# A change to a kernel

A Trainium2 kernel in Tile for eight cores. Each change is traced through the code before it is run; then its result is given, and at the end why.

## The inputs

From the reference program:

~~~python
kernel_name = 'mk_seq_preln_d1_jaxref_r4_fa48b6'
_drawn_inputs = setup_float32
def setup_float32(seed: int=0):
    np.random.seed(seed)
    _w = jnp.asarray
    def _L0_attn_setup():
        import jax, jax.numpy as jnp
        import numpy as np
        H = 16
        W = 128
        NEG = -1000000000.0
        key = jax.random.key(0)
        k1, k2 = jax.random.split(key)
        x = jax.random.normal(k1, (4, 1024, 256), dtype=jnp.float32)
        w_qkv = jax.random.normal(k2, (256, 768), dtype=jnp.float32) * 0.02
        return {'x': x, 'w_qkv': w_qkv}
    _L0_attn_in = _L0_attn_setup()
    def _L0_ffn_setup():
        import jax, jax.numpy as jnp
        import numpy as np
        ALPHA = 1.702
        LIMIT = 7.0
        K = 2
        key = jax.random.key(0)
        ks = jax.random.split(key, 4)
        B, S, H, E, I = (1, 256, 256, 8, 256)
        return {'hidden_states': jax.random.normal(ks[0], (B, S, H), jnp.float32), 'router_weight': jax.random.normal(ks[1], (E, H), jnp.float32), 'router_bias': jnp.zeros((E,), jnp.float32), 'gate_up_proj': jax.random.normal(ks[2], (E, H, 2 * I), jnp.float32) * 0.02, 'gate_up_bias': jnp.zeros((E, 2 * I), jnp.float32), 'down_proj': jax.random.normal(ks[3], (E, I, H), jnp.float32) * 0.02, 'down_bias': jnp.zeros((E, H), jnp.float32)}
    _L0_ffn_in = _L0_ffn_setup()
    _d = {'L0_attn_x': _L0_attn_in['x'], 'L0_attn_w_qkv': _L0_attn_in['w_qkv'], 'L0_ffn_router_weight': _L0_ffn_in['router_weight'], 'L0_ffn_router_bias': _L0_ffn_in['router_bias'], 'L0_ffn_gate_up_proj': _L0_ffn_in['gate_up_proj'], 'L0_ffn_gate_up_bias': _L0_ffn_in['gate_up_bias'], 'L0_ffn_down_proj': _L0_ffn_in['down_proj'], 'L0_ffn_down_bias': _L0_ffn_in['down_bias']}
    _x0 = _d['L0_attn_x']
    _d['L0_attn_x'] = jax.random.normal(jax.random.fold_in(jax.random.key(0), 1), (32, 512, 256), dtype=_x0.dtype)
    del _x0
    return _d
def setup_float32(seed=0):
    import zlib
    import numpy as np
    out = dict(_drawn_inputs(seed))
    spreads = {'L0_ffn_router_bias': (0.0, 2.0),
     'L0_ffn_gate_up_bias': (0.0, 0.439),
     'L0_ffn_down_bias': (0.0, 0.1)}
    factors = {'L0_attn_w_qkv': 2.871}
    for name, (base, spread) in spreads.items():
        noise = np.random.default_rng([zlib.crc32(name.encode()), seed]).standard_normal(out[name].shape)
        drawn = base * np.exp(spread * noise) if base else spread * noise
        out[name] = jnp.asarray(drawn.astype(out[name].dtype))
    for name, factor in factors.items():
        out[name] = (out[name] * factor).astype(out[name].dtype)
    return out
def setup_inputs():
    return {k: jnp.asarray(v).astype(jnp.bfloat16) for k, v in setup_float32(0).items()}
~~~

## The kernel

This version passes the check below.

~~~python
import math
import ml_dtypes
import numpy as np
from concourse import bass, mybir
from concourse.libnrt import PhysicalAddress
from concourse.replica_groups import get_dma_mask_from_physical, logical_to_physical_core_id
BF = mybir.dt.bfloat16
FP16 = mybir.dt.float16
F32 = mybir.dt.float32
I32 = mybir.dt.int32
U32 = mybir.dt.uint32
U16 = mybir.dt.uint16
ACT = mybir.ActivationFunctionType
OP = mybir.AluOpType
AX = mybir.AxisListType
POOL = mybir.EngineType.Pool
NSEQ = 4
L = 512
NT = L // 128
D = 256
H = 16
NE = 8
BLOCKS = [[0], [1], [2], [3]]
NB = len(BLOCKS)
TS = 128
GT = 4
MAXB = max(len(b) for b in BLOCKS)
EPS = 1e-5
ALPHA = 1.702
LIMIT = 7.0
def input_shard_spec():
    return {}
def _consts():
    p = np.arange(128)
    row2 = np.zeros((128, 128))
    row2[0] = 2
    spread = np.zeros((128, 8, 128))
    for c in range(8):
        spread[c * 16 + p % 16, c, p] = 1
    groups = {
        "b": (np.float32, {
            "ident": np.eye(128),
            "upper": p[:, None] < p[None, :],
            "ones": np.ones((128, 128)),
            "row2": row2,
            "iota": np.tile(p, (128, 1)),
            "iota8": np.tile(np.arange(8), (128, 1)),
        }),
        "h": (np.float32, {"spread": spread.reshape(128, 1024)}),
        "f": (np.float32, {
            "par": np.stack([(p // 16) % 2 == 0, (p // 16) % 2 == 1], 1),
            "iota8f": np.tile(np.arange(8), (128, 1)),
            "tstart": np.tile(np.arange(2 * MAXB * NT + NE - 1) * TS, (128, 1)),
            "tok2": 2 * (np.arange(MAXB * NT)[None, :] * 128 + p[:, None]),
        }),
    }
    res = {}
    for g, (_, c) in groups.items():
        off, o = {}, 0
        for k, v in c.items():
            off[k] = (o, v.shape[1])
            o += v.shape[1]
        res[g] = off, np.ascontiguousarray(np.concatenate([np.asarray(v, np.float32) for v in c.values()], 1))
    return res
def _phys(logical):
    return PhysicalAddress.from_phys(logical_to_physical_core_id(logical))
def kernel(tc, ins, outs):
    from contextlib import ExitStack
    nc = tc.nc
    x_in, w_in = ins["L0_attn_x"], ins["L0_attn_w_qkv"]
    rw_in, rb_in = ins["L0_ffn_router_weight"], ins["L0_ffn_router_bias"]
    gu_in, gub_in = ins["L0_ffn_gate_up_proj"], ins["L0_ffn_gate_up_bias"]
    dn_in, dnb_in = ins["L0_ffn_down_proj"], ins["L0_ffn_down_bias"]
    out = outs[0]
    es = ExitStack()
    with es:
        P = lambda name, bufs=1: es.enter_context(tc.sbuf_pool(name=name, bufs=bufs))
        cpool = P("consts")
        pers = P("pers")
        seqp = P("seq", 2)
        expp = P("exp", 15)
        small = P("small", 4)
        moe = P("moe", 3)
        blk = P("blk", 1)
        ps_m = es.enter_context(tc.psum_pool(name="ps_m", bufs=3))
        es_att = ExitStack()
        ps_sc = es_att.enter_context(tc.psum_pool(name="ps_sc", bufs=2))
        ps_av = es_att.enter_context(tc.psum_pool(name="ps_av", bufs=1))
        ps_pg = [ps_m, "m"]
        pid = nc.sync.partition_id()
        xs = [pers.tile([128, NT, D], BF, name=f"x{s}") for s in range(NSEQ)]
        def load_x(s):
            nc.sync.dma_start(
                out=xs[s][:],
                in_=x_in[bass.ds(pid * NSEQ + s, 1)].rearrange("o (t p) d -> p (o t) d", p=128),
            )
        load_x(0)
        cst = {}
        tables = _consts()
        def load_consts(g, dt, np_dt):
            off, table = tables[g]
            src = nc.inline_tensor(table.astype(np_dt))
            t = cpool.tile([128, table.shape[1]], dt, name=f"c_{g}")
            nc.scalar.dma_start(out=t[:], in_=src[:, :])
            for k, (o, n) in off.items():
                cst[k] = t[:, o : o + n]
        load_consts("b", BF, ml_dtypes.bfloat16)
        load_consts("f", F32, np.float32)
        wqkv = cpool.tile([128, 2, 768], BF, name="wqkv")
        nc.scalar.dma_start(out=wqkv[:], in_=w_in[:, :].rearrange("(k p) f -> p k f", p=128))
        ident, par, upper, ones, row2 = (cst[k] for k in ("ident", "par", "upper", "ones", "row2"))
        mhalf = cpool.tile([128, NT, 1], F32, name="mhalf")
        nc.gpsimd.memset(mhalf[:], -0.5)
        for s in range(1, NSEQ):
            load_x(s)
        vaug = [pers.tile([128, H, 17], BF, name=f"vaug{i}") for i in range(NSEQ * NT)]
        wgu = cpool.tile([128, NE, 2, 512], BF, name="wgu")
        wdn = cpool.tile([128, NE, 2, D], BF, name="wdn")
        dnb = cpool.tile([128, NE, D], BF, name="dnb")
        rwT = cpool.tile([128, 2, NE], BF, name="rwT")
        def load_router():
            rw = cpool.tile([128, D], BF, name="rw")
            nc.gpsimd.memset(rw[:], 0.0)
            nc.sync.dma_start(out=rw[0:NE], in_=rw_in[:, :])
            rlast = cpool.tile([128, 1], F32, name="rlast")
            nc.vector.tensor_copy(out=rlast[:], in_=rw[:, 255:256])
            nc.vector.tensor_scalar(out=rw[:], in0=rw[:], scalar1=rlast[:], scalar2=None, op0=OP.subtract)
            nc.sync.dma_start(out=rw[0:NE, 255:256], in_=rb_in[:].rearrange("(e o) -> e o", o=1))
            pt = ps_m.tile([128, 2, 128], BF, name="pt_rw", tag="m")
            for k in range(2):
                nc.tensor.transpose(pt[:, k], rw[:, k * 128 : (k + 1) * 128], ident)
            nc.vector.tensor_copy(out=rwT[:], in_=pt[:, :, 0:NE])
        def load_experts():
            load_consts("h", FP16, np.float16)
            nc.sync.dma_start(out=wgu[:], in_=gu_in[:, :, :].rearrange("e (k p) f -> p e k f", p=128))
            nc.sync.dma_start(out=wdn[:], in_=dn_in[:, :, :].rearrange("e (k p) f -> p e k f", p=128))
            gub = cpool.tile([NE, 512], BF, name="gub")
            nc.sync.dma_start(out=gub[:], in_=gub_in[:, :])
            nc.gpsimd.tensor_scalar(out=gub[:, 256:512], in0=gub[:, 256:512], scalar1=1.0, scalar2=None, op0=OP.add)
            for e in range(NE):
                wlast = moe.tile([128, 1, 512], BF, name="wlast")
                nc.sync.dma_start(out=wlast[:], in_=gu_in[e : e + 1, 255:256, :].rearrange("e o f -> o e f").to_broadcast([128, 1, 512]))
                nc.gpsimd.tensor_tensor(
                    out=wgu[:, e], in0=wgu[:, e], in1=wlast[:].to_broadcast([128, 2, 512]), op=OP.subtract
                )
            nc.sync.dma_start(out=wgu[127:128, :, 1, :], in_=gub[:])
            nc.gpsimd.memset(dnb[:], 0.0)
            nc.sync.dma_start(out=dnb[0:1], in_=dnb_in[:, :].rearrange("(o e) f -> o e f", o=1))
        x1 = xs
        x2T = [pers.tile([128, len(q) * L, 2], BF, name=f"x2T{b}") for b, q in enumerate(BLOCKS)]
        recs = pers.tile([128, NSEQ * NT, H], F32, name="recs")
        logits = [blk.tile([128, len(q) * NT, NE], F32, name=f"logits{b}") for b, q in enumerate(BLOCKS)]
        obuf = xs
        stage = [nc.dram_tensor(f"stage{s}", [128, 7, NT, D], BF)[:, :, :, :] for s in range(2)]
        stage += [pers.tile([128, 7, NT, D], BF, name=f"stage{s}") for s in range(2, NSEQ)]
        def layernorm(src, dst):
            st = small.tile([128, NT, 6], F32, name="st")
            mv = small.tile([128, NT, 2], F32, name="mv")
            for t in range(NT):
                nc.vector.bn_stats(out=st[:, t], in_=src[:, t])
            for t in range(NT):
                nc.vector.bn_aggr(out=mv[:, t], in_=st[:, t])
            rs = small.tile([128, NT, 1], F32, name="rs")
            ve = small.tile([128, NT, 1], F32, name="ve")
            nc.vector.tensor_scalar(out=ve[:], in0=mv[:, :, 1:2], scalar1=EPS, scalar2=None, op0=OP.add)
            nc.gpsimd.tensor_tensor(out=rs[:], in0=ve[:], in1=mhalf[:], op=OP.pow)
            for t in range(NT):
                nc.vector.tensor_scalar(
                    out=dst[:, t], in0=src[:, t], scalar1=mv[:, t, 0:1], scalar2=rs[:, t],
                    op0=OP.subtract, op1=OP.mult,
                )
        pre = {}
        def pre_attn(s):
            xh = seqp.tile([128, NT, D], BF, name="xh")
            layernorm(xs[s], xh)
            pt = ps_m.tile([128, 2, L], BF, name="pt", tag="m")
            for k in range(2):
                for t in range(NT):
                    nc.tensor.transpose(pt[:, k, t * 128 : (t + 1) * 128], xh[:, t, k * 128 : (k + 1) * 128], ident)
            xT = seqp.tile([128, 2, L], BF, name="xT")
            nc.vector.tensor_copy(out=xT[:], in_=pt[:])
            kT = seqp.tile([128, 2, L], BF, name="kT")
            qe = seqp.tile([128, 2, 2, L], BF, name="qe")
            for f in range(2):
                pk = ps_m.tile([128, L], F32, name="pk", tag="m")
                for k in range(2):
                    nc.tensor.matmul(pk[:], wqkv[:, k, 256 + f * 128 : 256 + (f + 1) * 128], xT[:, k], start=k == 0, stop=k == 1)
                nc.vector.tensor_copy(out=kT[:, f], in_=pk[:])
                pq = ps_m.tile([128, L], F32, name="pq", tag="m")
                for k in range(2):
                    nc.tensor.matmul(pq[:], wqkv[:, k, f * 128 : (f + 1) * 128], xT[:, k], start=k == 0, stop=k == 1)
                for r in range(2):
                    nc.vector.tensor_scalar(out=qe[:, f, r], in0=pq[:], scalar1=par[:, r : r + 1], scalar2=None, op0=OP.mult)
            for t in range(NT):
                nc.gpsimd.memset(vaug[s * NT + t][:, :, 16:17], 1.0)
                pv = ps_m.tile([128, D], F32, name="pv", tag="m")
                for k in range(2):
                    nc.tensor.matmul(pv[:], xT[:, k, t * 128 : (t + 1) * 128], wqkv[:, k, 512:768], start=k == 0, stop=k == 1)
                nc.vector.tensor_copy(
                    out=vaug[s * NT + t][:, :, 0:16], in_=pv[:].rearrange("p (h e) -> p h e", h=H)
                )
            pre[s] = (kT, qe)
        def q_range(kb):
            return max(kb - 1, 0), min(kb + 2, NT)
        def attn(s):
            kT, qe = pre.pop(s)
            ex = {}
            pa = {}
            def av(n, f, r):
                if (f, r) == (0, 0):
                    pa[n] = ps_av.tile([128, H, 17], F32, name="pa")
                kbs = [kb for kb in range(NT) if abs(kb - n) <= 1]
                for j in range(4):
                    h = f * 8 + 2 * j + r
                    for i, kb in enumerate(kbs):
                        c = (n - q_range(kb)[0]) * 128
                        nc.tensor.matmul(
                            pa[n][:, h, :], ex[kb, f, r][:, j, c : c + 128], vaug[s * NT + kb][:, h, :],
                            start=i == 0, stop=i == len(kbs) - 1,
                        )
                if (f, r) == (1, 1):
                    g = s * NT + n
                    nc.vector.reciprocal(out=recs[:, g, :], in_=pa[n][:, :, 16])
                    at = small.tile([128, H, 16], BF, name="at")
                    nc.vector.tensor_tensor(
                        out=at[:], in0=pa[n][:, :, 0:16], in1=recs[:, g, :].unsqueeze(2).to_broadcast([128, H, 16]), op=OP.mult
                    )
                    nc.vector.tensor_tensor(
                        out=x1[s][:, n], in0=xs[s][:, n], in1=at[:].rearrange("p h e -> p (h e)"), op=OP.add
                    )
            def scores(kb, f, r):
                a, b = q_range(kb)
                n = (b - a) * 128
                et = expp.tile([128, 4, 384], BF, name="et")
                ex[kb, f, r] = et
                for jp in range(2):
                    sc = ps_sc.tile([128, 2, 512], F32, name="sc")
                    for i in range(2):
                        j = jp * 2 + i
                        nc.tensor.matmul(
                            sc[:, i, 0:n], kT[32 * j : 32 * j + 32, f, kb * 128 : (kb + 1) * 128],
                            qe[32 * j : 32 * j + 32, f, r, a * 128 : b * 128], start=True, stop=True,
                        )
                    nc.scalar.activation(
                        out=et[:, jp * 2 : jp * 2 + 2, 0:n], in_=sc[:, :, 0:n], func=ACT.Exp, scale=0.25
                    )
            todo = []
            for kb in range(NT):
                for f in range(2):
                    for r in range(2):
                        with tc.high_priority():
                            scores(kb, f, r)
                        if todo:
                            av(*todo.pop(0))
                        if kb > 0:
                            todo.append((kb - 1, f, r))
                        yield
            todo += [(NT - 1, f, r) for f in range(2) for r in range(2)]
            for one in todo:
                av(*one)
        def post(s):
            b, sb = next((b, q.index(s)) for b, q in enumerate(BLOCKS) if s in q)
            xh = seqp.tile([128, NT, D], BF, name="xh")
            layernorm(x1[s], xh)
            nc.gpsimd.memset(xh[:, :, 255:256], 1.0)
            pt = ps_m.tile([128, 2, L], BF, name="pt", tag="m")
            for k in range(2):
                for t in range(NT):
                    nc.tensor.transpose(pt[:, k, t * 128 : (t + 1) * 128], xh[:, t, k * 128 : (k + 1) * 128], ident)
            nc.vector.tensor_copy(
                out=x2T[b][:, sb * L : (sb + 1) * L, :], in_=pt[:].rearrange("p k t -> p t k")
            )
            pl = ps_m.tile([128, NT, NE], F32, name="pl", tag="m")
            for t in range(NT):
                for k in range(2):
                    o = sb * L + t * 128
                    nc.tensor.matmul(pl[:, t, :], x2T[b][:, o : o + 128, k], rwT[:, k, :], start=k == 0, stop=k == 1)
            nc.vector.tensor_copy(out=logits[b][:, sb * NT : (sb + 1) * NT, :], in_=pl[:])
        V = nc.vector
        def sizes(b):
            ntb = len(BLOCKS[b]) * NT
            ntiles = 2 * ntb * 128 // TS + NE - 1
            return ntb, ntiles, -(-ntiles // GT) * GT
        def route(b):
            NTB, NTILES, NTILES_G = sizes(b)
            lg = logits[b]
            vals = blk.tile([128, NTB, 8], F32, name=f"vals{b}")
            idx = blk.tile([128, NTB, 8], U32, name=f"idx{b}")
            for t in range(NTB):
                V.max(out=vals[:, t], in_=lg[:, t])
                V.max_index(out=idx[:, t], in_max=vals[:, t], in_values=lg[:, t])
            ev = blk.tile([128, NTB, 8], F32, name=f"ev{b}")
            V.tensor_tensor(out=ev[:], in0=vals[:], in1=vals[:, :, 0:1].to_broadcast([128, NTB, 8]), op=OP.subtract)
            nc.scalar.activation(out=ev[:], in_=ev[:], func=ACT.Exp)
            sm = blk.tile([128, NTB], F32, name=f"sm{b}")
            V.reduce_sum(out=sm[:], in_=ev[:], axis=AX.X)
            V.reciprocal(out=sm[:], in_=sm[:])
            pw = blk.tile([128, 2, NTB], F32, name=f"pw{b}")
            V.scalar_tensor_tensor(
                out=pw[:].rearrange("p k t -> p t k"), in0=ev[:, :, 0:2], scalar=0.5, in1=sm[:].unsqueeze(2).to_broadcast([128, NTB, 2]),
                op0=OP.mult, op1=OP.mult,
            )
            m12 = blk.tile([128, 2, NTB, NE], F32, name=f"m12{b}")
            for k in range(2):
                V.tensor_tensor(
                    out=m12[:, k], in0=idx[:, :, k : k + 1].to_broadcast([128, NTB, NE]),
                    in1=cst["iota8f"].unsqueeze(1).to_broadcast([128, NTB, NE]), op=OP.is_equal,
                )
            mm = blk.tile([128, NTB, NE], BF, name=f"mm{b}")
            V.tensor_tensor(out=mm[:], in0=m12[:, 0], in1=m12[:, 1], op=OP.add)
            pr = ps_m.tile([128, NTB + 1, NE], F32, name="pr", tag="m")
            nc.tensor.matmul(pr[:, 0:NTB, :], upper, mm[:], start=True, stop=False, skip_group_check=True)
            for i in range(NTB):
                nc.tensor.matmul(
                    pr[:, i + 1 :, :], ones, mm[:, i : i + 1, :].to_broadcast([128, NTB - i, NE]),
                    start=False, stop=i == NTB - 1, skip_group_check=True,
                )
            ci = blk.tile([128, NE], I32, name=f"ci{b}")
            V.tensor_scalar(out=ci[:], in0=pr[:, NTB, :], scalar1=float(TS - 1), scalar2=None, op0=OP.add)
            sh = int(math.log2(TS))
            V.tensor_scalar(out=ci[:], in0=ci[:], scalar1=sh, scalar2=sh, op0=OP.arith_shift_right, op1=OP.logical_shift_left)
            cf = blk.tile([128, NE], F32, name=f"cf{b}")
            V.tensor_copy(out=cf[:], in_=ci[:])
            end = blk.tile([128, NE], F32, name=f"end{b}")
            zero8 = blk.tile([128, NE], F32, name=f"zero8{b}")
            nc.gpsimd.memset(zero8[:], 0.0)
            V.tensor_tensor_scan(out=end[:], data0=cf[:], data1=zero8[:], initial=0.0, op0=OP.add, op1=OP.add)
            beg = blk.tile([128, NE], F32, name=f"beg{b}")
            V.tensor_tensor(out=beg[:], in0=end[:], in1=cf[:], op=OP.subtract)
            rk = blk.tile([128, NTB, NE], F32, name=f"rk{b}")
            V.tensor_tensor(out=rk[:], in0=pr[:, 0:NTB, :], in1=beg[:].unsqueeze(1).to_broadcast([128, NTB, NE]), op=OP.add)
            sl = blk.tile([128, 2, NTB, NE], F32, name=f"sl{b}")
            for k in range(2):
                V.tensor_tensor(out=sl[:, k], in0=m12[:, k], in1=rk[:], op=OP.mult)
            slot = blk.tile([128, 2 * NTB], F32, name=f"slot{b}")
            V.reduce_sum(out=slot[:], in_=sl[:].rearrange("p k t e -> p (k t) e"), axis=AX.X)
            cmp = blk.tile([1, NTILES, NE], F32, name=f"cmp{b}")
            V.tensor_tensor(
                out=cmp[:], in0=cst["tstart"][0:1, 0:NTILES].unsqueeze(2).to_broadcast([1, NTILES, NE]),
                in1=end[0:1, :].unsqueeze(1).to_broadcast([1, NTILES, NE]), op=OP.is_ge,
            )
            te = blk.tile([1, NTILES], F32, name=f"te{b}")
            V.reduce_sum(out=te[:], in_=cmp[:], axis=AX.X)
            tei = blk.tile([1, NTILES], I32, name=f"tei{b}")
            V.tensor_scalar(out=tei[:], in0=te[:], scalar1=float(NE - 1), scalar2=None, op0=OP.min)
            sloti = blk.tile([128, 2 * NTB], I32, name=f"sloti{b}")
            V.tensor_copy(out=sloti[:], in_=slot[:])
            rt = blk.tile([128, 2, 2 * NTB], I32, name=f"rt{b}")
            V.tensor_scalar(out=rt[:, 0], in0=sloti[:], scalar1=TS - 1, scalar2=None, op0=OP.bitwise_and)
            V.tensor_scalar(out=rt[:, 1], in0=sloti[:], scalar1=sh, scalar2=None, op0=OP.arith_shift_right)
            rtf = blk.tile([128, 2, 2 * NTB], BF, name=f"rtf{b}")
            V.tensor_copy(out=rtf[:], in_=rt[:])
            ohr = blk.tile([128, 2 * NTB, TS], FP16, name=f"ohr{b}")
            V.tensor_tensor(
                out=ohr[:], in0=rtf[:, 0].unsqueeze(2).to_broadcast([128, 2 * NTB, TS]),
                in1=cst["iota"].unsqueeze(1).to_broadcast([128, 2 * NTB, TS]), op=OP.is_equal,
            )
            oht = blk.tile([128, 2 * NTB, NTILES_G], FP16, name=f"oht{b}")
            V.tensor_tensor(
                out=oht[:], in0=rtf[:, 1].unsqueeze(2).to_broadcast([128, 2 * NTB, NTILES_G]),
                in1=cst["iota"][:, 0:NTILES_G].unsqueeze(1).to_broadcast([128, 2 * NTB, NTILES_G]), op=OP.is_equal,
            )
            rhs = blk.tile([128, 2 * NTB, 2, NTILES_G], FP16, name=f"rhs{b}")
            V.tensor_tensor(
                out=rhs[:, :, 0].rearrange("p (k t) n -> p k t n", k=2), in0=oht[:].rearrange("p (k t) n -> p k t n", k=2),
                in1=cst["tok2"][:, 0:NTB].unsqueeze(1).unsqueeze(3).to_broadcast([128, 2, NTB, NTILES_G]), op=OP.mult,
            )
            V.tensor_tensor(
                out=rhs[:, :, 1], in0=oht[:],
                in1=pw[:].rearrange("p k t -> p (k t)").unsqueeze(2).to_broadcast([128, 2 * NTB, NTILES_G]), op=OP.mult,
            )
            pi = ps_m.tile([128, 2, NTILES_G], F32, name="pi", tag="m")
            for q in range(2 * NTB):
                nc.tensor.matmul(pi[:], ohr[:, q], rhs[:, q], start=q == 0, stop=q == 2 * NTB - 1)
            tokh = blk.tile([128, NTILES_G], FP16, name=f"tokh{b}")
            V.tensor_copy(out=tokh[:], in_=pi[:, 0])
            pslot = blk.tile([128, NTILES_G], F32, name=f"pslot{b}")
            V.tensor_copy(out=pslot[:], in_=pi[:, 1])
            pgi = ps_m.tile([128, 8, NTILES_G], F32, name="pgi", tag="m")
            for c in range(8):
                nc.tensor.matmul(pgi[:, c], cst["spread"][:, c * 128 : (c + 1) * 128], tokh[:], start=True, stop=True)
            gi = blk.tile([128, NTILES_G * TS // 16], U16, name=f"gi{b}")
            V.tensor_copy(out=gi[:].rearrange("p (t c) -> p c t", c=8), in_=pgi[:])
            return tei, sloti, pslot, gi
        def experts(b, r):
            tei, sloti, pslot, gi = r
            NTB, NTILES, NTILES_G = sizes(b)
            yd = nc.dram_tensor(f"y_slots{b}", [NTILES * TS, D], BF)
            wg = wgu[:].rearrange("p e k f -> p (e k f)")
            wd = wdn[:].rearrange("p e k f -> p (e k f)")
            bd = dnb[:].rearrange("p e f -> p (e f)")
            xg = {}
            def gate_up(j):
                g, gj = divmod(j, GT)
                if gj == 0:
                    xg[g] = moe.tile([128, GT * TS, 2], BF, name="xg")
                    nc.gpsimd.indirect_copy(
                        out=xg[g][:], data=x2T[b][:],
                        idxs=gi[:, g * GT * TS // 16 : (g + 1) * GT * TS // 16], i_know_this_is_slow=True,
                    )
                e = nc.tensor.value_load(tei[0:1, j : j + 1], min_val=0, max_val=NE - 1)
                pg = ps_pg[0].tile([128, 4, TS], F32, name="pg", tag=ps_pg[1])
                for c in range(4):
                    for k in range(2):
                        nc.tensor.matmul(
                            pg[:, c], wg[:, bass.ds(e * 1024 + (k * 512 + c * 128), 128)],
                            xg[g][:, gj * TS : (gj + 1) * TS, k], start=k == 0, stop=k == 1,
                        )
                gate, up = pg[:, 0:2].rearrange("p c t -> p (c t)"), pg[:, 2:4].rearrange("p c t -> p (c t)")
                th = moe.tile([128, 2 * TS], BF, name="th")
                nc.scalar.activation(out=th[:], in_=gate, func=ACT.Tanh, scale=ALPHA / 2)
                uc = moe.tile([128, 2 * TS], BF, name="uc")
                V.tensor_scalar(out=uc[:], in0=up, scalar1=1.0 - LIMIT, scalar2=1.0 + LIMIT, op0=OP.max, op1=OP.min)
                V.scalar_tensor_tensor(out=uc[:], in0=gate, scalar=LIMIT, in1=uc[:], op0=OP.min, op1=OP.mult)
                ac = moe.tile([128, 2, TS], BF, name="ac")
                V.scalar_tensor_tensor(
                    out=ac[:].rearrange("p c t -> p (c t)"), in0=th[:], scalar=1.0, in1=uc[:], op0=OP.add, op1=OP.mult
                )
                return e, ac
            def down(j, e, ac):
                py = ps_m.tile([128, D], F32, name="py", tag="m")
                nc.tensor.matmul(py[:], row2, bd[:, bass.ds(e * 256, 256)], start=True, stop=False)
                for k in range(2):
                    nc.tensor.matmul(py[:], ac[:, k], wd[:, bass.ds(e * 512 + k * 256, 256)], start=False, stop=k == 1)
                y = moe.tile([128, D], BF, name="y")
                nc.scalar.activation(out=y[:], in_=py[:], func=ACT.Copy, scale=pslot[:, j : j + 1])
                nc.sync.dma_start(out=yd[j * TS : (j + 1) * TS, :], in_=y[:])
            prev = None
            for j in range(NTILES):
                cur = j, *gate_up(j)
                if prev:
                    down(*prev)
                prev = cur
                yield
            down(*prev)
            yield
            for k in range(2):
                for t in range(NTB):
                    s = BLOCKS[b][t // NT]
                    q = k * NTB + t
                    nc.gpsimd.indirect_dma_start(
                        out=xs[s][:, t % NT], out_offset=None, in_=yd[:, :],
                        in_offset=bass.IndirectOffsetOnAxis(ap=sloti[:].bitcast(U32)[:, q : q + 1], axis=0),
                        compute_op=OP.add,
                    )
        with tc.collective(replica_groups=[list(range(8))], shared_outs=[t[:] for t in stage], sems=NSEQ) as cc:
            def send(b):
                for arm in tc.SwitchCoreId([POOL], n=128):
                    r = arm.logical % 8
                    base = arm.logical - r
                    if r:
                        to = _phys(base)
                        for s in BLOCKS[b]:
                            cc.remote_dma(
                                stage[s][:, r - 1], obuf[s][:], remote_sem=cc.sems[s], pid=to.pnc, routing_id=to.rid,
                                dma_engine_mask=get_dma_mask_from_physical(arm.pa.phys, to.phys),
                            )
                    elif b == 0:
                        cc.wait_entry_barrier(synchronizes=[t[:] for t in stage])
            def collect(b):
                for arm in tc.SwitchCoreId([POOL], n=128):
                    r = arm.logical % 8
                    base = arm.logical - r
                    if r == 0:
                        n = sum(
                            get_dma_mask_from_physical(_phys(base + q).phys, arm.pa.phys).bit_count() for q in range(1, 8)
                        )
                        for s in BLOCKS[b]:
                            cc.wait_inc(cc.sems[s], n, acquire=[stage[s][:]])
                for s in BLOCKS[b]:
                    for q in range(8):
                        nc.sync.dma_start(
                            out=out[NSEQ * q + s].rearrange("(t p) d -> p t d", p=128),
                            in_=stage[s][:, q - 1] if q else obuf[s][:], cond=(pid == 0), cond_hint=True,
                        )
            def attention(s):
                for i, _ in enumerate(attn(s)):
                    if i == 6 and s + 1 < NSEQ:
                        pre_attn(s + 1)
                    yield
                post(s)
                yield
            def run(*gens):
                for g in gens:
                    for _ in g:
                        pass
            def merge(a, na, b, nb):
                ib = 0
                for ia, _ in enumerate(a):
                    while ib < nb and ib * na < ia * nb:
                        next(b)
                        ib += 1
                run(b)
            with tc.high_priority():
                pre_attn(0)
            load_router()
            run(attention(0))
            load_experts()
            r = [route(0)]
            def chain(*gens):
                for g in gens:
                    yield from g
            def routing(b):
                r.append(route(b))
                yield
            n = 17
            nt = sizes(0)[1]
            merge(chain(attention(1), routing(1)), n + 1, experts(0, r[0]), nt)
            merge(chain(attention(2), routing(2)), n + 1, experts(1, r[1]), nt)
            send(0)
            send(1)
            merge(chain(attention(3), routing(3)), n + 1, experts(2, r[2]), nt)
            collect(0)
            collect(1)
            send(2)
            es_att.close()
            ps_pg[:] = [es.enter_context(tc.psum_pool(name="ps_pg", bufs=4)), "pg"]
            run(experts(3, r[3]))
            collect(2)
            send(3)
            collect(3)
~~~

## The check

Each version is built for the chip and then run in the instruction-level simulator with its race detector on. The run must end, and the outputs must be finite and agree with the reference within bounds. A version can fail by a data race, a semaphore race, a deadlock, NaN or inf, wrong values, a read of memory that it has not written, or a refusal by the build. The simulator fills memory that was never written with NaN and refuses most reads of bytes that still belong to an earlier tile. Tile gives a tile its slot at its first write; tiles of one tag take their slots in the order in which the code first writes them, while other ready work may be reordered; a deadlock over slots is found when the kernel is built.

## Change 1, to the kernel above

~~~diff
--- before.py
+++ after.py
@@ -20,7 +20,7 @@
 D = 256
 H = 16
 NE = 8
-BLOCKS = [[0], [1], [2], [3]]
+BLOCKS = [[0, 1], [2, 3]]
 NB = len(BLOCKS)
 TS = 128
 GT = 4
@@ -81,12 +81,13 @@
         expp = P("exp", 15)
         small = P("small", 4)
         moe = P("moe", 3)
+        xgp = P("xgp", 6)
+        wring = P("wring", 5)
         blk = P("blk", 1)
         ps_m = es.enter_context(tc.psum_pool(name="ps_m", bufs=3))
         es_att = ExitStack()
         ps_sc = es_att.enter_context(tc.psum_pool(name="ps_sc", bufs=2))
         ps_av = es_att.enter_context(tc.psum_pool(name="ps_av", bufs=1))
-        ps_pg = [ps_m, "m"]
         pid = nc.sync.partition_id()
         xs = [pers.tile([128, NT, D], BF, name=f"x{s}") for s in range(NSEQ)]
         def load_x(s):
@@ -114,8 +115,9 @@
         for s in range(1, NSEQ):
             load_x(s)
         vaug = [pers.tile([128, H, 17], BF, name=f"vaug{i}") for i in range(NSEQ * NT)]
-        wgu = cpool.tile([128, NE, 2, 512], BF, name="wgu")
-        wdn = cpool.tile([128, NE, 2, D], BF, name="wdn")
+        wall = cpool.tile([128, NE, 1536], BF, name="wall")
+        wgu = wall[:, :, 0:1024].rearrange("p e (k f) -> p e k f", k=2)
+        wdn = wall[:, :, 1024:1536].rearrange("p e (k f) -> p e k f", k=2)
         dnb = cpool.tile([128, NE, D], BF, name="dnb")
         rwT = cpool.tile([128, 2, NE], BF, name="rwT")
         def load_router():
@@ -132,8 +134,8 @@
             nc.vector.tensor_copy(out=rwT[:], in_=pt[:, :, 0:NE])
         def load_experts():
             load_consts("h", FP16, np.float16)
-            nc.sync.dma_start(out=wgu[:], in_=gu_in[:, :, :].rearrange("e (k p) f -> p e k f", p=128))
-            nc.sync.dma_start(out=wdn[:], in_=dn_in[:, :, :].rearrange("e (k p) f -> p e k f", p=128))
+            nc.sync.dma_start(out=wgu, in_=gu_in[:, :, :].rearrange("e (k p) f -> p e k f", p=128))
+            nc.sync.dma_start(out=wdn, in_=dn_in[:, :, :].rearrange("e (k p) f -> p e k f", p=128))
             gub = cpool.tile([NE, 512], BF, name="gub")
             nc.sync.dma_start(out=gub[:], in_=gub_in[:, :])
             nc.gpsimd.tensor_scalar(out=gub[:, 256:512], in0=gub[:, 256:512], scalar1=1.0, scalar2=None, op0=OP.add)
@@ -386,24 +388,28 @@
             tei, sloti, pslot, gi = r
             NTB, NTILES, NTILES_G = sizes(b)
             yd = nc.dram_tensor(f"y_slots{b}", [NTILES * TS, D], BF)
-            wg = wgu[:].rearrange("p e k f -> p (e k f)")
-            wd = wdn[:].rearrange("p e k f -> p (e k f)")
-            bd = dnb[:].rearrange("p e f -> p (e f)")
             xg = {}
             def gate_up(j):
                 g, gj = divmod(j, GT)
                 if gj == 0:
-                    xg[g] = moe.tile([128, GT * TS, 2], BF, name="xg")
+                    xg[g] = xgp.tile([128, GT * TS, 2], BF, name="xg")
                     nc.gpsimd.indirect_copy(
                         out=xg[g][:], data=x2T[b][:],
                         idxs=gi[:, g * GT * TS // 16 : (g + 1) * GT * TS // 16], i_know_this_is_slow=True,
                     )
-                e = nc.tensor.value_load(tei[0:1, j : j + 1], min_val=0, max_val=NE - 1)
-                pg = ps_pg[0].tile([128, 4, TS], F32, name="pg", tag=ps_pg[1])
+                e = nc.sync.value_load(tei[0:1, j : j + 1], min_val=0, max_val=NE - 1)
+                wt = wring.tile([128, 1792], BF, name="wt")
+                nc.sync.dma_start(
+                    out=wt[:, 0:1536], in_=wall[:].rearrange("p e f -> p (e f)")[:, bass.ds(e * 1536, 1536)]
+                )
+                nc.sync.dma_start(
+                    out=wt[:, 1536:1792], in_=dnb[:].rearrange("p e f -> p (e f)")[:, bass.ds(e * 256, 256)]
+                )
+                pg = ps_pg.tile([128, 4, TS], F32, name="pg")
                 for c in range(4):
                     for k in range(2):
                         nc.tensor.matmul(
-                            pg[:, c], wg[:, bass.ds(e * 1024 + (k * 512 + c * 128), 128)],
+                            pg[:, c], wt[:, k * 512 + c * 128 : k * 512 + (c + 1) * 128],
                             xg[g][:, gj * TS : (gj + 1) * TS, k], start=k == 0, stop=k == 1,
                         )
                 gate, up = pg[:, 0:2].rearrange("p c t -> p (c t)"), pg[:, 2:4].rearrange("p c t -> p (c t)")
@@ -416,12 +422,14 @@
                 V.scalar_tensor_tensor(
                     out=ac[:].rearrange("p c t -> p (c t)"), in0=th[:], scalar=1.0, in1=uc[:], op0=OP.add, op1=OP.mult
                 )
-                return e, ac
-            def down(j, e, ac):
-                py = ps_m.tile([128, D], F32, name="py", tag="m")
-                nc.tensor.matmul(py[:], row2, bd[:, bass.ds(e * 256, 256)], start=True, stop=False)
+                return wt, ac
+            def down(j, wt, ac):
+                py = ps_py.tile([128, D], F32, name="py")
+                nc.tensor.matmul(py[:], row2, wt[:, 1536:1792], start=True, stop=False)
                 for k in range(2):
-                    nc.tensor.matmul(py[:], ac[:, k], wd[:, bass.ds(e * 512 + k * 256, 256)], start=False, stop=k == 1)
+                    nc.tensor.matmul(
+                        py[:], ac[:, k], wt[:, 1024 + k * 256 : 1280 + k * 256], start=False, stop=k == 1
+                    )
                 y = moe.tile([128, D], BF, name="y")
                 nc.scalar.activation(out=y[:], in_=py[:], func=ACT.Copy, scale=pslot[:, j : j + 1])
                 nc.sync.dma_start(out=yd[j * TS : (j + 1) * TS, :], in_=y[:])
@@ -475,7 +483,7 @@
                         )
             def attention(s):
                 for i, _ in enumerate(attn(s)):
-                    if i == 6 and s + 1 < NSEQ:
+                    if i == 2 and s + 1 < NSEQ:
                         pre_attn(s + 1)
                     yield
                 post(s)
@@ -496,26 +504,17 @@
             load_router()
             run(attention(0))
             load_experts()
-            r = [route(0)]
-            def chain(*gens):
-                for g in gens:
-                    yield from g
-            def routing(b):
-                r.append(route(b))
-                yield
-            n = 17
-            nt = sizes(0)[1]
-            merge(chain(attention(1), routing(1)), n + 1, experts(0, r[0]), nt)
-            merge(chain(attention(2), routing(2)), n + 1, experts(1, r[1]), nt)
+            run(attention(1))
+            r0 = route(0)
+            run(attention(2))
+            run(attention(3))
+            es_att.close()
+            ps_pg = es.enter_context(tc.psum_pool(name="ps_pg", bufs=3))
+            ps_py = es.enter_context(tc.psum_pool(name="ps_py", bufs=2))
+            r1 = route(1)
+            run(experts(0, r0))
             send(0)
+            run(experts(1, r1))
+            collect(0)
             send(1)
-            merge(chain(attention(3), routing(3)), n + 1, experts(2, r[2]), nt)
-            collect(0)
             collect(1)
-            send(2)
-            es_att.close()
-            ps_pg[:] = [es.enter_context(tc.psum_pool(name="ps_pg", bufs=4)), "pg"]
-            run(experts(3, r[3]))
-            collect(2)
-            send(3)
-            collect(3)
~~~

### Trace

1. The hunks, in order.
- `BLOCKS = [[0, 1], [2, 3]]`: two blocks of two sequences. MAXB=2, so `tstart`, `tok2`, x2T, logits and every `blk` tile change shape.
- New SBUF pools `xgp` (6) and `wring` (5); the `ps_pg = [ps_m, "m"]` list goes.
- `wall` replaces `wgu` and `wdn`, which become views of it; the two loads drop `[:]`.
- `gate_up`: `xg` moves to `xgp`. The expert index is loaded on sync, two DMAs fill `wt`, and `pg` comes from `ps_pg`.
- `down`: reads `wt`; `py` comes from `ps_py`.
- `pre_attn(s + 1)` moves from i == 6 to i == 2.
- The driver runs attention and experts without merging, opens `ps_pg` (3) and `ps_py` (2) after `es_att.close()`, and calls send/collect for blocks 0 and 1 only.

2. Shapes for b=0: NTB = 2*4 = 8, ntiles = 2*8*128/128 + 7 = 23, NTILES_G = 24. `tstart` has 2*2*4+7 = 23 columns and is read as `0:NTILES` = 23. `tok2` has 8 columns, read `0:8`. `iota[:, 0:24]` lies inside 128. All fit.

3. Are token numbers still exact in FP16? The largest `tok2` is 2*1023 = 2046, an even integer below 2048, and FP16 holds integers exactly up to 2048. `tokh` and the one-hot `spread` matmul keep it. Unused slots yield index 0, which is inside x2T's 1024*2 elements. Exact.

4. PSUM banks. While attention runs: `ps_m` 3, `ps_sc` 2 slots of 2*512*4 = 4096 bytes (4 banks), `ps_av` 1 slot of 16*17*4 = 1088 bytes (1 bank), 8 in all. After the close: 3 + 3 (`pg` 2048 bytes) + 2 (`py` 1024, padded to a bank) = 8. The route tiles are small: `pr` 9*8*4 = 288 bytes, `pi` 192, `pgi` 768. PSUM is full but not exceeded.

5. Are the new views right? `wall[:, :, 0:1024]` viewed as `p e k f` puts (k, f) at k*512+f, and `wt[:, k * 512 + c * 128 : ...]` reads that offset. The down half begins at 1024 and is read at `1024 + k * 256 : 1280 + k * 256`. The bias fills 1536:1792. The dynamic slice reaches at most 7*1536+1536 = 12288 = 8*1536. The subtract of `wlast` and the write `wgu[127:128, :, 1, :]` go through the same tile, so the later `wt` copies depend on them. Every byte of `wt` that is read has a writer.

6. Could `wring` or `xgp` deadlock? At j=0 slot 0 is written; `down(0)` follows `gate_up(1)`. At j=5 the ring needs slot 0 back, released by `down(0)`'s matmuls, written three trips earlier. At j=22 the same distance holds. `xgp` has 6 slots and 6 groups a block; block 1's first group needs block 0's tiles 0..3 finished, all earlier in the code. No cycle: the sync queue's `yd` store waits for `y`, which needs earlier work.

7. Does the earlier `pre_attn` disturb `kT`/`qe`? With two bufs, `pre_attn(1)` takes the second slot while attention(0) holds the first. `pre_attn(2)` comes inside attention(1), and its slot's last reader is attention(0), already written. `xh` is used by `pre_attn(s + 1)` and then `post(s)`, in that order. This is a reordering only.

8. Names and order in the driver. `ps_pg` and `ps_py` are assigned before any `experts` body runs. `route(0)` follows `run(attention(1))`, whose `post(1)` writes the second half of `logits[0]`; `route(1)` follows `post(3)`. `spread` is loaded in `load_experts`, before `route(0)`. Nothing is read before its writer.

9. Collectives: `send(0)` sends s=0,1 on `cc.sems[0]` and `[1]`, with the entry barrier in its b == 0 arm; `send(1)` uses 2 and 3. Each semaphore has one waiter, with n summed over 7 peers. `collect(0)` precedes `send(1)` on Pool; on cores with r != 0 it does not wait, so no cross-core cycle forms.

10. SBUF space: the two new pools grow without anything else closing (`es_att` holds PSUM pools only). Bytes per partition, tiles rounded to 32.
- cpool: c_b 1312, c_f 192, wqkv 3072, mhalf 32, wall 24576, dnb 4096, rwT 32, rw 512, rlast 32, c_h 2048, gub 1024 = 36928.
- pers: xs 4*2048 = 8192; vaug 16*544 = 8704; x2T 2*4096 = 8192; recs 1024; stage 2*14336 = 28672. Sum 54784.
- seq: (2048+2048+2048+4096)*2 = 20480.
- exp: 15*3072 = 46080.
- small: (96+32+32+32+512)*4 = 2816.
- moe: (wlast 1024 + th, uc, ac, y 512 each)*3 = 9216.
- xgp: 6*2048 = 12288.
- wring: 5*3584 = 17920.

11. `blk`, one block. logits, vals, idx, ev 1024; sm 32, pw 64, m12 512, mm 128; ci, cf, end, zero8, beg 160; rk 256, sl 512, slot 64; cmp 23*8*4 = 736 (one partition, but bytes are reserved on all); te, tei 192; sloti 64; rt 128, rtf 64; ohr 16*128*2 = 4096; oht 768; rhs 1536; tokh 64, pslot 96, gi 384. Sum 10880, two blocks 21760.

12. Total: 36928 + 54784 + 20480 + 46080 + 2816 + 9216 + 12288 + 17920 + 21760 = 222272 bytes, or 217.1 KiB. The Trainium skill's page "SBUF — State Buffer" gives 224 KiB active per partition, of which about 208 KiB (212992 bytes) remain after the 16 KiB descriptor scratch. The excess is 9280 bytes.

13. Does the same sum clear the passing kernel? There `xg` sits in moe (+6144), xgp and wring are absent (-30208), c_f is 128 (-64), and blk is 4 blocks of 5376 = 21504 (-256). That gives 222272 + 6144 - 30208 - 64 - 256 = 197888 bytes, 193.3 KiB, inside the limit. Could the new pools share space with a dead one? `exp` and `seq` are entered in `es` by `P`, as are `xgp` and `wring`, so all are open together. Rounding cannot recover 9 KiB.

14. Weighing: the data flow, indices, PSUM and semaphores hold up as traced. The one fault is the SBUF total, which is independent of schedule and met at build, before any instruction runs. The remaining doubt is whether the builder's usable limit is the stated 208 KiB or closer to 224. The forecast is that the build refuses the kernel for lack of SBUF space.

Verdict before the run: the build refuses it (chance of passing: 17 in 100).

### Result

The version was refused by the build.

~~~text
ValueError: Not enough space for pool "blk" with 21.25 kb per partition, max_allocated=0 in MemoryType.SB. There was 12.03125 kb per partition left
Pool allocated at kernel.py:90
~~~

## Trying a fix

Steps 10 to 12 found it. The message's 21.25 kb is step 11's 21760 bytes of `blk`; 12.03125 kb left is 12320 bytes, so 9440 are missing. `xgp` and `wring` set it off. Four `et` slots give back 12288 and spare both new rings.

~~~diff
--- before.py
+++ after.py
@@ -79,5 +79,5 @@
         pers = P("pers")
         seqp = P("seq", 2)
-        expp = P("exp", 15)
+        expp = P("exp", 11)
         small = P("small", 4)
         moe = P("moe", 3)
~~~

Free space before `blk` becomes 24608 bytes against 21760, leaving 2848. The risk is a slot deadlock: the `et` of score step t is last read by the `av` issued after step t+9's scores, so ten tiles are live and 11 slots suffice. The hidden risks are the 46 `value_load` calls and new DMAs on sync; their regions and ring distances trace as sound. A pass is likely. Chance of passing: 82 in 100.

The patched version was refused by the build.

~~~text
ValueError: Unable to balance aps with more than 3 dims for APs wall_166 and L0_ffn_gate_up_proj with shapes [128, 8, 2, 512] and [128, 16, 1, 512]; aps [[12288, 128], [1536, 8], [512, 2], [1, 512]] and [[512, 128], [65536, 16], [1, 1], [1, 512]]
Generated at kernel.py:137
ant_traceback:   File "test.py", line 546, in test_kernel
_ret = kernel(tc, ins, outs)
File "kernel.py", line 506, in kernel
load_experts()
File "kernel.py", line 137, in load_experts
nc.sync.dma_start(out=wgu, in_=gu_in[:, :, :].rearrange("e (k p) f -> p e k f", p=128))
I-697:  SP DMACopy wait:S[DMAHW1_88]>=16 out=[sym_ap(wall_166)] in=[sym_ap(L0_ffn_gate_up_proj)] queue=qSPDynamicHW mode=Copy oob_is_err=True cce_op=AluOpType.bypass single_packet=False ant_dge_precooked=False  update:S[DMAHW1_88]+=16 layer=timed_kernel
~~~

### A second try, on top of the first

The space refusal is gone; the 11 slots cured it, and a second fault that it hid now shows. The message names the `wgu` load. Change 1 made `wgu` a view of `wall`, whose rows are 1536 long while an expert fills 1024, so e, step 1536, no longer merges with k, step 512. Balanced against the DRAM side's runs of 512, the tile side is p, e, k, f: four dims, the message's [128, 8, 2, 512]; the limit is 3. The DRAM side still merges e and k: 131072 = 2*65536. Before, the tile's e step was 1024 = 2*512 and merged too. The `wdn` load has the same slip, with e at 1536 against k at 256. One DMA per k drops that dim on both sides and keeps `wall`. The `gub` write already fixes k, and the `wt` copies are contiguous per partition.

~~~diff
--- before.py
+++ after.py
@@ -135,6 +135,7 @@
         def load_experts():
             load_consts("h", FP16, np.float16)
-            nc.sync.dma_start(out=wgu, in_=gu_in[:, :, :].rearrange("e (k p) f -> p e k f", p=128))
-            nc.sync.dma_start(out=wdn, in_=dn_in[:, :, :].rearrange("e (k p) f -> p e k f", p=128))
+            for k in range(2):
+                nc.sync.dma_start(out=wgu[:, :, k, :], in_=gu_in[:, k * 128 : (k + 1) * 128, :].rearrange("e p f -> p e f"))
+                nc.sync.dma_start(out=wdn[:, :, k, :], in_=dn_in[:, k * 128 : (k + 1) * 128, :].rearrange("e p f -> p e f"))
             gub = cpool.tile([NE, 512], BF, name="gub")
             nc.sync.dma_start(out=gub[:], in_=gub_in[:, :])
~~~

Each load now has the dims p, e and f on both sides, 3 in all, with the same bytes landing at k*512 or 1024 + k*256 of each expert's row. Two more DMAs need no SBUF. The first message came before any run, so values and the sync `value_load` registers are still untested. They trace as sound, so a pass is likelier than not. Chance of passing: 78 in 100.

The patched version passed the check.

The run confirms both cures for the check: the pools fit with 11 `et` slots, and the split loads build and give right values; the patched version was not run on a chip. It keeps both rings and `wall`, and gives up four slots of room for `et` tiles ahead of their readers. The message named only the `wgu` load, so the `wdn` split was not proven needed alone.

## Why change 1 failed

Two rules decide the case, both from the code and the messages. Pools open together must fit together, and `P` enters them all in `es`; before the change there was no `wring` and `xg` had three slots. The build will not balance the two sides of a DMA when that takes more than three dims on a side; separate `wgu` and `wdn` tiles gave an e step of exactly two k steps, which let e and k merge. The patched version takes 209984 bytes by the trace's tile sums.

On a chip. The build refuses this version, so no program exists and nothing reaches a chip.

The trace in hindsight. The forecast of a refusal for space was right. Steps 10, 11 and 13 decided it. Step 12's "The excess is 9280 bytes" is low by 160: the message gives 21760 - 12320 = 9440. Step 14's "The one fault is the SBUF total" is too narrow: step 5 checked the offsets of the new views but not how many dims their loads keep, and the second refusal came from there. Step 14's "met at build" holds, and its doubt between 208 KiB and "closer to 224" is settled: the printed tiles and the remainder make 212832 bytes, just under 208 KiB. Step 6 says `down(0)` was "written three trips earlier" than j=5; it is written in trip 1, four trips earlier, which leaves its conclusion standing. Step 1's "every `blk` tile" changing shape is too wide: `ci`, `cf`, `end`, `zero8` and `beg` stay `[128, NE]`, and step 11 counts them correctly.

To carry over. When a change adds SBUF pools or slots, add up in bytes all pools open at the same time against about 208 KiB per partition. Check which exit stack holds each pool, because a pool whose tiles are finished still takes space until its stack closes. When a tile becomes a view of a wider one, recount which dims of its DMAs still merge on each side: here the build refused to balance a tile side that came to four dims against a DRAM side whose e and k still merged.
